# Starting the layer-1 FFN one group earlier and rescheduling its bank hand-offs, low-part pass and output projections

A Trainium2 kernel in raw Bass, reviewed for correctness before it was run.

## The reference

~~~python
import numpy as np
import jax
import jax.numpy as jnp
def _softmax(x, axis=-1):
    return jax.nn.softmax(x, axis=axis)
def _gelu(x):
    return jax.nn.gelu(x, approximate=True)
def _silu(x):
    return jax.nn.silu(x)
def _sigmoid(x):
    return jax.nn.sigmoid(x)
def _layernorm(x, axis=-1, eps=1e-05):
    m = jnp.mean(x, axis=axis, keepdims=True)
    v = jnp.var(x, axis=axis, keepdims=True)
    return (x - m) / jnp.sqrt(v + eps)
def _scatter_add(tgt, idx, src, axis=0):
    return tgt.at[idx].add(src)
def _segment_sum(src, seg, n):
    return jax.ops.segment_sum(src, seg, n)
kernel_name = 'mk_prb_d2_jaxref_r8_40df3d'
def setup_inputs(seed: int=0):
    np.random.seed(seed)
    _w = jnp.asarray
    def _L0_attn_setup():
        import jax, jax.numpy as jnp
        import numpy as np
        STATE_SIZE = 16
        HIDDEN = 256
        DT_RANK = 64
        BATCH = 2
        SEQ = 256
        key = jax.random.key(seed)
        ks = jax.random.split(key, 8)
        scale = lambda fan_in: 1.0 / np.sqrt(fan_in)
        inp = {'input': jax.random.normal(ks[0], (BATCH, SEQ, HIDDEN), dtype=jnp.float32), 'W_dt_in': jax.random.uniform(ks[1], (DT_RANK, HIDDEN), jnp.float32, -scale(HIDDEN), scale(HIDDEN)), 'W_dt_out': jax.random.uniform(ks[2], (HIDDEN, DT_RANK), jnp.float32, -scale(DT_RANK), scale(DT_RANK)), 'b_dt_out': jax.random.uniform(ks[3], (HIDDEN,), jnp.float32, -scale(DT_RANK), scale(DT_RANK)), 'W_B': jax.random.uniform(ks[4], (STATE_SIZE, HIDDEN), jnp.float32, -scale(HIDDEN), scale(HIDDEN)), 'W_C': jax.random.uniform(ks[5], (STATE_SIZE, HIDDEN), jnp.float32, -scale(HIDDEN), scale(HIDDEN)), 'D': jax.random.normal(ks[6], (HIDDEN,), dtype=jnp.float32), 'A_log': jnp.log(jnp.tile(jnp.arange(1, STATE_SIZE + 1, dtype=jnp.float32), (HIDDEN, 1)))}
        return inp
    _L0_attn_in = _L0_attn_setup()
    def _L0_ffn_setup():
        import jax, jax.numpy as jnp
        import numpy as np
        D_MODEL = 256
        D_EXPERT = 1024
        EPS = 1e-08
        def ternary_quant(w):
            scale = jnp.mean(jnp.abs(w)) + EPS
            q = jnp.clip(jnp.round(w / scale), -1.0, 1.0) * scale
            return w + jax.lax.stop_gradient(q - w)
        key = jax.random.key(seed)
        k_x, k_up, k_gate, k_down = jax.random.split(key, 4)
        std_in = 1.0 / np.sqrt(D_MODEL)
        std_exp = 1.0 / np.sqrt(D_EXPERT)
        return {'x': jax.random.normal(k_x, (4, 256, D_MODEL), dtype=jnp.float32), 'W_up': jax.random.normal(k_up, (D_EXPERT, D_MODEL), dtype=jnp.float32) * std_in, 'W_gate': jax.random.normal(k_gate, (D_EXPERT, D_MODEL), dtype=jnp.float32) * std_in, 'W_down': jax.random.normal(k_down, (D_MODEL, D_EXPERT), dtype=jnp.float32) * std_exp}
    _L0_ffn_in = _L0_ffn_setup()
    def _L1_attn_setup():
        import jax, jax.numpy as jnp
        import numpy as np
        D_MODEL = 256
        NUM_HEADS = 16
        D_K = D_MODEL // NUM_HEADS
        def _heads(t, B, S):
            return t.reshape(B, S, NUM_HEADS, D_K).transpose(0, 2, 1, 3)
        key = jax.random.key(seed)
        ks = jax.random.split(key, 9)
        s = 1.0 / np.sqrt(D_MODEL)
        x = jax.random.normal(ks[0], (4, 512, D_MODEL), dtype=jnp.float32)
        wq = jax.random.uniform(ks[1], (D_MODEL, D_MODEL), jnp.float32, -s, s)
        bq = jax.random.uniform(ks[2], (D_MODEL,), jnp.float32, -s, s)
        wk = jax.random.uniform(ks[3], (D_MODEL, D_MODEL), jnp.float32, -s, s)
        bk = jax.random.uniform(ks[4], (D_MODEL,), jnp.float32, -s, s)
        wv = jax.random.uniform(ks[5], (D_MODEL, D_MODEL), jnp.float32, -s, s)
        bv = jax.random.uniform(ks[6], (D_MODEL,), jnp.float32, -s, s)
        wo = jax.random.uniform(ks[7], (D_MODEL, D_MODEL), jnp.float32, -s, s)
        bo = jax.random.uniform(ks[8], (D_MODEL,), jnp.float32, -s, s)
        return {'x': x, 'wq': wq, 'bq': bq, 'wk': wk, 'bk': bk, 'wv': wv, 'bv': bv, 'wo': wo, 'bo': bo}
    _L1_attn_in = _L1_attn_setup()
    def _L1_ffn_setup():
        import jax, jax.numpy as jnp
        import numpy as np
        EPS = 1e-08
        def _quantize(w):
            gamma = jnp.mean(jnp.abs(w))
            return jnp.clip(jnp.round(w / (gamma + EPS)), -1.0, 1.0)
        def _bitlinear(x, w):
            return jnp.matmul(x, _quantize(w).T)
        key = jax.random.key(seed)
        k1, k2, k3, k4 = jax.random.split(key, 4)
        d, h = (256, 704)
        x = jax.random.normal(k1, (4, 256, d), dtype=jnp.float32)
        w1 = jax.random.normal(k2, (h, d), dtype=jnp.float32)
        w2 = jax.random.normal(k3, (h, d), dtype=jnp.float32)
        w3 = jax.random.normal(k4, (d, h), dtype=jnp.float32)
        return {'x': x, 'w1': w1, 'w2': w2, 'w3': w3}
    _L1_ffn_in = _L1_ffn_setup()
    _d = {'L0_attn_input': _L0_attn_in['input'], 'L0_attn_W_dt_in': _L0_attn_in['W_dt_in'], 'L0_attn_W_dt_out': _L0_attn_in['W_dt_out'], 'L0_attn_b_dt_out': _L0_attn_in['b_dt_out'], 'L0_attn_W_B': _L0_attn_in['W_B'], 'L0_attn_W_C': _L0_attn_in['W_C'], 'L0_attn_D': _L0_attn_in['D'], 'L0_attn_A_log': _L0_attn_in['A_log'], 'L0_ffn_W_up': _L0_ffn_in['W_up'], 'L0_ffn_W_gate': _L0_ffn_in['W_gate'], 'L0_ffn_W_down': _L0_ffn_in['W_down'], 'L1_attn_wq': _L1_attn_in['wq'], 'L1_attn_bq': _L1_attn_in['bq'], 'L1_attn_wk': _L1_attn_in['wk'], 'L1_attn_bk': _L1_attn_in['bk'], 'L1_attn_wv': _L1_attn_in['wv'], 'L1_attn_bv': _L1_attn_in['bv'], 'L1_attn_wo': _L1_attn_in['wo'], 'L1_attn_bo': _L1_attn_in['bo'], 'L1_ffn_w1': _L1_ffn_in['w1'], 'L1_ffn_w2': _L1_ffn_in['w2'], 'L1_ffn_w3': _L1_ffn_in['w3']}
    _x0 = _d['L0_attn_input']
    _d['L0_attn_input'] = jax.random.normal(jax.random.fold_in(jax.random.key(seed), 1), (4, 1024, 256), dtype=_x0.dtype)
    del _x0
    return _d
def reference(L0_attn_input, L0_attn_W_dt_in, L0_attn_W_dt_out, L0_attn_b_dt_out, L0_attn_W_B, L0_attn_W_C, L0_attn_D, L0_attn_A_log, L0_ffn_W_up, L0_ffn_W_gate, L0_ffn_W_down, L1_attn_wq, L1_attn_bq, L1_attn_wk, L1_attn_bk, L1_attn_wv, L1_attn_bv, L1_attn_wo, L1_attn_bo, L1_ffn_w1, L1_ffn_w2, L1_ffn_w3):
    def _L0_attn_ref(input, W_dt_in, W_dt_out, b_dt_out, W_B, W_C, D, A_log):
        import jax, jax.numpy as jnp
        import numpy as np
        STATE_SIZE = 16
        HIDDEN = 256
        DT_RANK = 64
        BATCH = 2
        SEQ = 256
        A = -jnp.exp(A_log)
        B = jnp.einsum('bsh,nh->bsn', input, W_B)
        C = jnp.einsum('bsh,nh->bsn', input, W_C)
        dt = jnp.einsum('bsh,rh->bsr', input, W_dt_in)
        dt = jnp.einsum('bsr,hr->bsh', dt, W_dt_out) + b_dt_out
        dt = jax.nn.softplus(dt)
        A_disc = jnp.exp(A[None, None] * dt[..., None])
        B_disc = dt[..., None] * B[:, :, None, :]
        def step(x, t):
            a_t, b_t, c_t, u_t = t
            x = a_t * x + b_t * u_t[..., None]
            y = jnp.einsum('bn,bhn->bh', c_t, x) + D * u_t
            return (x, y)
        xs = (jnp.moveaxis(A_disc, 1, 0), jnp.moveaxis(B_disc, 1, 0), jnp.moveaxis(C, 1, 0), jnp.moveaxis(input, 1, 0))
        x0 = jnp.zeros((input.shape[0], D.shape[0], A_log.shape[1]), dtype=input.dtype)
        _, ys = jax.lax.scan(step, x0, xs)
        return jnp.moveaxis(ys, 0, 1)
    def _L0_ffn_ref(x, W_up, W_gate, W_down):
        import jax, jax.numpy as jnp
        import numpy as np
        D_MODEL = 256
        D_EXPERT = 1024
        EPS = 1e-08
        def ternary_quant(w):
            scale = jnp.mean(jnp.abs(w)) + EPS
            q = jnp.clip(jnp.round(w / scale), -1.0, 1.0) * scale
            return w + jax.lax.stop_gradient(q - w)
        wu = ternary_quant(W_up)
        wg = ternary_quant(W_gate)
        wd = ternary_quant(W_down)
        up = jnp.einsum('bsd,ed->bse', x, wu)
        gate = jnp.einsum('bsd,ed->bse', x, wg)
        hidden = jax.nn.silu(up) * gate
        return jnp.einsum('bse,de->bsd', hidden, wd)
    def _L1_attn_ref(x, wq, bq, wk, bk, wv, bv, wo, bo):
        import jax, jax.numpy as jnp
        import numpy as np
        D_MODEL = 256
        NUM_HEADS = 16
        D_K = D_MODEL // NUM_HEADS
        def _heads(t, B, S):
            return t.reshape(B, S, NUM_HEADS, D_K).transpose(0, 2, 1, 3)
        B, S, _ = x.shape
        Q = _heads(x @ wq.T + bq, B, S)
        K = _heads(x @ wk.T + bk, B, S)
        V = _heads(x @ wv.T + bv, B, S)
        Q = jax.nn.elu(Q) + 1.0
        K = jax.nn.elu(K) + 1.0
        KV = jnp.einsum('bhsd,bhse->bhde', K, V)
        QKV = jnp.einsum('bhsd,bhde->bhse', Q, KV)
        K_sum = jnp.sum(K, axis=-2)
        QK_sum = jnp.einsum('bhsd,bhd->bhs', Q, K_sum)
        out = QKV / (QK_sum[..., None] + 1e-08)
        out = out.transpose(0, 2, 1, 3).reshape(B, S, D_MODEL)
        return out @ wo.T + bo
    def _L1_ffn_ref(x, w1, w2, w3):
        import jax, jax.numpy as jnp
        import numpy as np
        EPS = 1e-08
        def _quantize(w):
            gamma = jnp.mean(jnp.abs(w))
            return jnp.clip(jnp.round(w / (gamma + EPS)), -1.0, 1.0)
        def _bitlinear(x, w):
            return jnp.matmul(x, _quantize(w).T)
        x1 = _bitlinear(x, w1)
        x2 = _bitlinear(x, w2)
        hidden = jax.nn.sigmoid(x1) * x2
        return _bitlinear(hidden, w3)
    x = L0_attn_input
    xn = _layernorm(x, axis=-1)
    x = x + _L0_attn_ref(xn, L0_attn_W_dt_in, L0_attn_W_dt_out, L0_attn_b_dt_out, L0_attn_W_B, L0_attn_W_C, L0_attn_D, L0_attn_A_log) + _L0_ffn_ref(xn, L0_ffn_W_up, L0_ffn_W_gate, L0_ffn_W_down)
    xn = _layernorm(x, axis=-1)
    x = x + _L1_attn_ref(xn, L1_attn_wq, L1_attn_bq, L1_attn_wk, L1_attn_bk, L1_attn_wv, L1_attn_bv, L1_attn_wo, L1_attn_bo) + _L1_ffn_ref(xn, L1_ffn_w1, L1_ffn_w2, L1_ffn_w3)
    return x
_drawn_inputs = setup_inputs
def setup_inputs(seed=0):
    import zlib
    import numpy as np
    out = dict(_drawn_inputs(seed))
    spreads = {}
    factors = {'L1_attn_wq': 64.0,
     'L1_attn_bq': 193.351,
     'L1_attn_wk': 64.0,
     'L1_attn_bk': 200.0,
     'L1_attn_wv': 64.0,
     'L1_attn_bv': 64.0,
     'L1_attn_wo': 54.33,
     'L1_attn_bo': 200.0}
    for name, (base, spread) in spreads.items():
        noise = np.random.default_rng([zlib.crc32(name.encode()), seed]).standard_normal(out[name].shape)
        drawn = base * np.exp(spread * noise) if base else spread * noise
        out[name] = jnp.asarray(drawn.astype(out[name].dtype))
    for name, factor in factors.items():
        out[name] = (out[name] * factor).astype(out[name].dtype)
    return out
~~~

## The kernel before

This version passed the check below.

Parts that the change does not touch are left out, as marked.

~~~python
import concourse.bass as bass
from concourse import mybir
from contextlib import ExitStack
P = 128
NBATCH, T, H = 4, 1024, 256
BLK = 512
NJ = T // BLK
NT = T // P
KC = H // P
NS, RANK = 16, 64
CB, NQ, SB = 32, 4, 4
NSB = NS // SB
UNITS = KC * NSB * NQ
F0, F1 = 1024, 704
FT0, FT1 = F0 // P, -(-F1 // P)
F1_LAST = F1 - (FT1 - 1) * P
HEADS, DK = 16, 16
HPC = HEADS // KC
OW = P + HPC
LN_EPS, Q_EPS, DEN_EPS = 1e-5, 1e-8, 1e-8
X_SCALE = 2.0 ** 11
UP_Q = 2.0 ** -12
W2_Q = 2.0 ** -5
W3_Q = 2.0 ** -7
S0, S1 = NJ * FT0, NJ * FT1
GROUPS = NJ * KC * NSB
UPB = KC * NSB * NQ
UNITS = NJ * UPB
BT = BLK // P
HID0 = 11
RING = 3
PROD = 6
LEAD = 2
RAW1 = FT1 * H
FRONT = {1: 2, 0: 10}
TOKENS_G = (0, 2)
FFN1_G, KV_G, Q_G = 3, 3, 7
ATTEND_G = 9
DOWN_G = 9
OUT_GROUPS = {13: (0,), 14: (1,), 15: (2, 3)}
ADD_OUT = {14: (0,), 15: (1,)}
def at(batch, per_batch, n):
    i, back = batch
    return i * per_batch + (n - back * per_batch)
def slot0(s):
    return s if s < HID0 else s - FT0
def user_before(u, ring):
    if u >= ring:
        return u - ring
    return max(v for v in range(UNITS) if v % ring == u) - UNITS
def wait(engine, semaphore, count):
    if not isinstance(count, int) or count > 0:
        engine.wait_ge(semaphore, count)
def two_layer_kernel(nc, x_tok, x_cm, w_in, w_dt_out, b_dt, d_skip, a_log, w_up, w_gate, w_down,
                     wq, bq, wkv, bkv, wo, bo, w1, w2, w3, ident_in, reduce_in, heads_in, head_of_in, out):
    f32, f16 = mybir.dt.float32, mybir.dt.float16
    ALU, ACT = mybir.AluOpType, mybir.ActivationFunctionType
    with ExitStack() as ctx:
        def sb(name, shape, dt=f32):
            return ctx.enter_context(nc.sbuf_tensor(name, shape, dt))
        def ps(name, shape):
            return ctx.enter_context(nc.psum_tensor(name, shape, f32))
        def sem(name):
            return ctx.enter_context(nc.semaphore(name))
# ... lines 65 to 109 left out
        xh1, xl1 = parts1[:, 0], parts1[:, 1]
        hid1_raw = sb("hid1_raw", [P, S1 * BLK])
        hid1 = hid1_raw[:, :].bitcast(f16).rearrange("p (s w t) -> p s w t", s=S1, w=2)
        x2tok = hid1_raw[:, 0:NT * H].rearrange("p (t h) -> p t h", h=H)
        th1 = sb("th1", [P, 2, BLK])
# ... lines 115 to 162 left out
        xn_tok1 = sem("xn_tok1")
        xnt_ps1 = sem("xnt_ps1"); xh_done1 = sem("xh_done1"); xl_done1 = sem("xl_done1")
        q_ps = sem("q_ps"); qm_done = sem("qm_done"); qe_done = sem("qe_done"); qf_done = sem("qf_done")
        kv_ps = sem("kv_ps"); kv_sb = sem("kv_sb"); km_done = sem("km_done"); ke_done = sem("ke_done")
        kf_done = sem("kf_done"); kv_acc = sem("kv_acc")
        ksum_done = sem("ksum_done"); kvx_done = sem("kvx_done")
        u1_ps = sem("u1_ps"); g1_ps = sem("g1_ps"); th1_done = sem("th1_done")
        r1_done = sem("r1_done"); hi1_done = sem("hi1_done"); lo1_done = sem("lo1_done")
        o_ps = sem("o_ps"); den_done = sem("den_done"); otok_done = sem("otok_done")
        ot_ps = sem("ot_ps"); ot_done = sem("ot_done")
        y2_ps = sem("y2_ps"); out_done = sem("out_done")
        out_dram = [sem(f"out_dram{j}") for j in range(NJ)]
        rstd_self = sem("rstd_self")
        scratch = nc.dram_tensor("bc_scratch", (2 * NS, BLK), f32, kind="Internal").ap()
# ... lines 177 to 179 left out
        def rows1(s):
            return F1_LAST if s % FT1 == FT1 - 1 else P
        @block.sync
        def _(sp):
# ... lines 184 to 206 left out
            def layer0(i, first, last):
                b = (i, 0)
                def count(per_batch, n):
                    return n if first else sp.to_reg(at(b, per_batch, n))
                def tokens(batch, j, transposed):
                    sp.wait_ge(xnt_ps0, transposed)
# ... lines 213 to 273 left out
        def _(act):
            act.wait_ge(w_small, 11 * 16)
            nc.scalar.activation(a_neg[:, :], a_neg[:, :], ACT.Exp).then_inc(aneg_done, 1)
            def magnitudes(layer):
                if layer == 0:
                    act.wait_ge(w_raw0, 3 * 16)
                else:
                    act.wait_ge(w_raw1, 4 * 16)
                    act.wait_ge(raw_tail, 1)
# ... lines 283 to 326 left out
            def body(i, l0, l1, more, first=False):
                b, m = (i, 0), (i, 1)
                fronts = {1: front_steps(b), 0: front_steps((i, -1))}
                def decay_ahead(u):
                    if u + LEAD < UNITS:
                        decay(b, u + LEAD, first)
                    elif more:
                        decay((i, -1), u + LEAD - UNITS)
                def tanh0(s):
# ... lines 336 to 340 left out
                def high0(s):
                    act.wait_ge(r0_done, at(b, S0, s + 1))
                    if s >= HID0 or not first:
                        act.wait_ge(down_ps, at(b, 4, 2 if s >= HID0 else 0 if s >= HID0 - FT0 else -2))
                    nc.scalar.activation(hid0[:, slot0(s), 0, :], th0[:, s % 2, :], ACT.Copy).then_inc(hi0_done, 1)
                def tokens1(p):
# ... lines 347 to 366 left out
                def tanh1(s):
                    act.wait_ge(u1_ps, at(m, S1, s + 1))
                    if s >= 2:
                        act.wait_ge(lo1_done, at(m, S1, s - 1))
                    nc.scalar.activation(th1[0:rows1(s), s % 2, :], pb[0:rows1(s), 0, :], ACT.Tanh).then_inc(th1_done, 1)
                def high1(s):
                    act.wait_ge(r1_done, at(m, S1, s + 1))
                    nc.scalar.activation(hid1[0:rows1(s), s, 0, :], th1[0:rows1(s), s % 2, :], ACT.Copy)\
                        .then_inc(hi1_done, 1)
                def attended(p):
                    act.wait_ge(ot_ps, at(m, 4, p + 1))
                    nc.scalar.activation(qf[:, :, 2 * p * P:(2 * p + 2) * P],
                                         pb[:, 0, :].rearrange("p (c t) -> p c t", c=KC), ACT.Copy)\
                        .then_inc(ot_done, 1)
                def store(n):
                    j, c = n // KC, n % KC
                    act.wait_ge(out_done, at(m, 4, n + 1))
                    act.dma_start(out[m[0] - m[1], c * P:(c + 1) * P, j * BLK:(j + 1) * BLK],
                                  xn1[:, c, j * BLK:(j + 1) * BLK]).then_inc(out_dram[j], 16)
                for g in range(GROUPS):
                    s1 = g - FFN1_G if l1 and 0 <= g - FFN1_G < S1 else None
                    if l0:
                        decay_ahead(4 * g)
# ... lines 390 to 392 left out
                        tanh0(g)
                    if l1:
                        if g == TOKENS_G[0]:
                            tokens1(0)
                            tokens1(1)
                        for j in range(NJ):
                            if g == TOKENS_G[j] + 2:
                                parts1_of(j)
                        for t in range(2 * (g - KV_G - 1), 2 * (g - KV_G)):
                            if 0 <= t < NT:
                                k_feature(t)
                        for n in range(2 * (g - Q_G - 1), 2 * (g - Q_G)):
                            if 0 <= n < 4:
                                q_feature(n)
# ... lines 407 to 413 left out
                    if s1 is not None:
                        high1(s1)
                    if l1 and 0 <= g - ATTEND_G - 1 < NT // 2:
                        attended(g - ATTEND_G - 1)
                    if l0:
                        for j, f in FRONT.items():
                            if (j or more) and g == f + 4:
                                fronts[j][3](j)
                        decay_ahead(4 * g + 3)
                        for j, f in FRONT.items():
                            if (j or more) and g == f + 1:
                                fronts[j][0](j)
                            if (j or more) and g == f + 2:
                                fronts[j][1](j)
                            if (j or more) and g == f + 4:
                                fronts[j][4](j)
                    if l1:
                        if g == TOKENS_G[1]:
                            tokens1(2)
                            tokens1(3)
                        for n in ADD_OUT.get(g, ()):
                            store(n)
                if l1:
                    store(2)
                    store(3)
                    for j in range(NJ):
                        act.wait_ge(out_dram[j], at(m, 32, 32))
            parts0, low, softplus_parts, softplus_exp, softplus_ln = front_steps((0, 0), first=True)
            parts0(0)
            low(0)
            magnitudes(0)
            softplus_parts(0)
            softplus_exp(0)
            softplus_ln(0)
            magnitudes(1)
            act.wait_ge(setup_dve, 2)
            for u in range(LEAD):
                decay((0, 0), u, first=True)
            body(0, True, False, True, first=True)
            with act.Fori(1, NBATCH - 1) as i:
                body(i, True, True, True)
            body(NBATCH - 1, True, True, False)
            body(NBATCH, False, True, False)
        @block.gpsimd
        def _(pool):
# ... lines 459 to 493 left out
            def body(i, l0, l1, more, first=False):
                b, m = (i, 0), (i, 1)
                power, _, _ = front_steps(m, None)
                fronts = {1: front_steps(b, 2 if first else at(b, 4, 1)),
                          0: front_steps((i, -1), 3 if first else at(b, 4, 3))}
                def rstd_of1(j):
                    power(1, slice(j * BT, (j + 1) * BT), agg1, at(m, 2, j + 1), rstd1,
                          at(b, 4, 2 * j if l0 else j - 1))
                def into_state_ahead(u):
                    if u + LEAD < UNITS:
                        into_state(b, u + LEAD, first)
                    elif more:
                        into_state((i, -1), u + LEAD - UNITS)
                def q_sum(n):
                    c, j = n % 2, n // 2
                    pool.wait_ge(qe_done, at(m, 4, n + 1))
                    part = qf[:, c, j * BLK:(j + 1) * BLK]
                    nc.gpsimd.tensor_tensor(out=part, in0=part, in1=q_min[:, n % 2, :], op=ALU.add)\
                        .then_inc(qf_done, 1)
                def low0(b, s):
                    pool.wait_ge(hi0_done, at(b, S0, s + 1))
                    nc.gpsimd.tensor_tensor(out=hid0[:, slot0(s), 1, :], in0=th0[:, s % 2, :],
                                            in1=hid0[:, slot0(s), 0, :], op=ALU.subtract).then_inc(lo0_done, 1)
                def low1(s):
                    rows = rows1(s)
                    pool.wait_ge(hi1_done, at(m, S1, s + 1))
                    nc.gpsimd.tensor_tensor(out=hid1[0:rows, s, 1, :], in0=th1[0:rows, s % 2, :],
                                            in1=hid1[0:rows, s, 0, :], op=ALU.subtract).then_inc(lo1_done, 1)
                for g in range(GROUPS):
                    if l0:
                        into_state_ahead(4 * g)
                    if g == 0 and l1:
                        low0(m, S0 - 1)
                    if l1:
                        for j in range(NJ):
                            if g == TOKENS_G[j] + 1:
                                rstd_of1(j)
                    if l0:
                        into_state_ahead(4 * g + 1)
                        if g:
                            low0(b, g - 1)
                        into_state_ahead(4 * g + 2)
                    if l1 and 0 <= g - 1 - FFN1_G < S1:
                        low1(g - 1 - FFN1_G)
                    if l1:
                        for n in range(2 * (g - Q_G - 1), 2 * (g - Q_G)):
                            if 0 <= n < 4:
                                q_sum(n)
                    if l0:
                        into_state_ahead(4 * g + 3)
                        for j, f in FRONT.items():
                            _, rstd_of0, time_step = fronts[j]
                            if (j or more) and g == f:
                                rstd_of0(j)
                            if (j or more) and g == f + 4:
                                time_step(j)
            _, rstd_of0, time_step = front_steps((0, 0), 1)
            rstd_of0(0)
            time_step(0)
            for u in range(LEAD):
                into_state((0, 0), u, first=True)
            body(0, True, False, True, first=True)
            with pool.Fori(1, NBATCH - 1) as i:
                body(i, True, True, True)
            body(NBATCH - 1, True, True, False)
            body(NBATCH, False, True, False)
        @block.vector
        def _(dve):
# ... lines 562 to 620 left out
            def body(i, l0, l1, more, first=False):
                b, m = (i, 0), (i, 1)
                fronts = {1: front_steps(b), 0: front_steps((i, -1))}
                def unit(u):
# ... lines 625 to 629 left out
                    nc.vector.tensor_tensor_scan(out=xs[:, :], data0=a_ring[:, u % RING, :],
                                                 data1=b_ring[:, u % RING, :],
                                                 initial=carry[:, v:v + 1] if j else 0.0,
                                                 op0=ALU.mult, op1=ALU.add).then_inc(scan_done, 1)
                    if u >= PROD or not first:
# ... lines 635 to 656 left out
                def add_down(b, j, c):
                    dve.wait_ge(down_ps, at(b, 4, 2 * j + c + 1))
                    dve.wait_ge(y_free, at(b, 4, 2 * j + c + 1))
                    if l1 and j == 0:
                        dve.wait_ge(out_done, at(m, 4, c + 1))
                    nc.vector.scalar_tensor_tensor(out=x2[:, c, j * BLK:(j + 1) * BLK], in0=acc[:, c, :],
                                                   scalar=sdown[:, 1:2], in1=xt[:, j, c, :],
                                                   op0=ALU.mult, op1=ALU.add).then_inc(x2_done, 1)
                def low_part1(j):
                    for c in range(KC):
                        cut = slice(j * BLK, (j + 1) * BLK)
                        dve.wait_ge(xh_done1, at(m, 4, 2 * j + c + 1))
                        nc.vector.scalar_tensor_tensor(out=xl1[:, c, cut], in0=pb[:, c, :], scalar=X_SCALE,
                                                       in1=xh1[:, c, cut], op0=ALU.mult, op1=ALU.subtract)\
                            .then_inc(xl_done1, 1)
                def moments1(j):
                    dve.wait_ge(x2_tok, at(m, 4, 2 * j + 2))
# ... lines 674 to 713 left out
                def divide(t):
                    r, half = t % 2, (t + 1) % 2
                    dve.wait_ge(o_ps, at(m, 8, t + 1))
                    bank = pb[:, half, 0:KC * OW].rearrange("p (c w) -> p c w", c=KC)
                    nc.vector.tensor_scalar(den[:, r, 0, :].rearrange("p (c h) -> p c h", c=KC), bank[:, :, P:OW],
                                            DEN_EPS, None, ALU.add).then_inc(den_done, 1)
                    dve.wait_ge(den_done, at(m, 16, 2 * t + 1))
                    nc.vector.reciprocal(den[:, r, 1, :], den[:, r, 0, :]).then_inc(den_done, 1)
                    dve.wait_ge(den_done, at(m, 16, 2 * t + 2))
                    for c in range(KC):
                        last = nc.vector.tensor_tensor(
                            out=otok[:, r, c * P:(c + 1) * P].rearrange("p (h e) -> p h e", e=DK),
                            in0=bank[:, c, 0:P].rearrange("p (h e) -> p h e", e=DK),
                            in1=den[:, r, 1, c * HPC:(c + 1) * HPC].unsqueeze(2).to_broadcast([P, HPC, DK]),
                            op=ALU.mult)
                    last.then_inc(otok_done, 1)
                def gate1(s):
                    rows = rows1(s)
                    slot = th1[0:rows, s % 2, :]
                    dve.wait_ge(th1_done, at(m, S1, s + 1))
                    dve.wait_ge(g1_ps, at(m, S1, s + 1))
                    nc.vector.scalar_tensor_tensor(out=slot, in0=slot, scalar=1.0, in1=pb[0:rows, 1, :],
                                                   op0=ALU.add, op1=ALU.mult).then_inc(r1_done, 1)
                def add_out(n):
                    j, c = n // KC, n % KC
                    cut = slice(j * BLK, (j + 1) * BLK)
                    dve.wait_ge(y2_ps, at(m, 4, n + 1))
                    nc.vector.scalar_tensor_tensor(out=xn1[:, c, cut], in0=pb[:, (n + 1) % 2, :],
                                                   scalar=cols[:, 3, c:c + 1], in1=x2[:, c, cut],
                                                   op0=ALU.add, op1=ALU.add).then_inc(out_done, 1)
                for g in range(GROUPS):
                    s1 = g - FFN1_G if l1 and 0 <= g - FFN1_G < S1 else None
                    if l0:
                        for j, f in FRONT.items():
# ... lines 748 to 750 left out
                        if g and g % 4 == 0:
                            add_y(b, g // 4 - 1)
                    if g == 0 and l1:
                        add_y(m, 3)
                    if l0:
                        gate0(g)
                    if l1:
                        for j in range(NJ):
                            if g == TOKENS_G[j] + 1:
                                moments1(j)
                    if l0:
                        unit(4 * g + 1)
                    if l1:
                        for j in range(NJ):
                            if g == TOKENS_G[j] + 1:
                                normalise1(j)
                            if g == TOKENS_G[j] + 2:
                                low_part1(j)
                        for t in range(2 * (g - KV_G - 1), 2 * (g - KV_G)):
                            if 0 <= t < NT:
                                k_feature(t)
                        if g == KV_G + 5:
                            head_blocks()
                        for n in ADD_OUT.get(g, ()):
                            add_out(n)
                    if s1 is not None:
                        gate1(s1)
                    if l0:
                        unit(4 * g + 2)
                    if l1:
                        for t in range(2 * (g - KV_G), 2 * (g - KV_G) + 2):
                            if 0 <= t < NT:
                                kv_bias(t)
                        for n in range(2 * (g - Q_G), 2 * (g - Q_G) + 2):
                            if 0 <= n < 4:
                                q_minimum(n)
                        if 0 <= g - ATTEND_G < NT // 2:
                            divide(2 * (g - ATTEND_G))
                    if l0:
                        unit(4 * g + 3)
                    if l1 and 0 <= g - ATTEND_G < NT // 2:
                        divide(2 * (g - ATTEND_G) + 1)
                    if l0:
                        for j, f in FRONT.items():
                            if (j or more) and g == f:
                                fronts[j][0](j)
                                fronts[j][1](j)
                        if g == GROUPS - 1:
                            add_down(b, 0, 0)
                            add_down(b, 0, 1)
                    if l1 and g < KC:
                        add_down(m, 1, g)
                if l1:
                    add_out(2)
                    add_out(3)
                    dve.wait_ge(out_done, at(m, 4, 4))
            moments0, normalise0, low_part0 = front_steps((0, 0))
            moments0(0)
            normalise0(0)
            low_part0(0)
            setup()
            thresholds()
            quantise(0, flat(q_up), raw0[:, 0, :], KC * F0, UP_Q)
            quantise(1, flat(q_gate), raw0[:, 1, :], KC * F0, UP_Q)
            quantise(2, flat(q_down), raw0[:, 2, :], KC * F0, 1.0)
            quantise(3, flat(q_w1), raw1[:, 0, 0:KC * F1], KC * F1, UP_Q)
            quantise(4, flat(q_w2), raw1[:, 1, 0:KC * F1], KC * F1, W2_Q)
            quantise(5, flat(q_w3), raw1[:, 2, :], RAW1, W3_Q)
            body(0, True, False, True, first=True)
            with dve.Fori(1, NBATCH - 1) as i:
                body(i, True, True, True)
            body(NBATCH - 1, True, True, False)
            body(NBATCH, False, True, False)
        @block.tensor
        def _(pe):
            mm = nc.tensor.matmul
            def wide(bank, w, f, rows, high, low, done):
                n = 0
                for k in range(KC):
                    for part in (high, low):
                        last = mm(bank[0:rows, :], w[:, k, f * P:f * P + rows], part[k],
                                  start=(n == 0), stop=(n == 2 * KC - 1))
                        n += 1
# ... lines 834 to 860 left out
            def body(i, l0, l1, more, first=False):
                b, m = (i, 0), (i, 1)
                fronts = {1: front_steps(b, b), 0: front_steps((i, -1), b)}
                def gated0(s):
                    j, f = s // FT0, s % FT0
                    high, low_ = [xh0[:, j, k, :] for k in range(KC)], [xl0[:, j, k, :] for k in range(KC)]
                    if s == 0 and first:
                        pe.wait_ge(pre_free, 2)
                    elif s == FRONT[1] + 2:
                        pe.wait_ge(xl_done0, at(b, 4, 4))
                    elif s == FRONT[1] + 3:
                        pe.wait_ge(low_sb, at(b, 2, 2))
                    elif s == FRONT[1] + 4:
                        pe.wait_ge(pre_free, at(b, 4, 4))
                    elif s == FRONT[0] + 2 and more:
                        pe.wait_ge(xl_done0, at(b, 4, 6))
                    elif s == FRONT[0] + 3 and more:
                        pe.wait_ge(low_sb, at(b, 2, 3))
                    elif s == FRONT[0] + 4 and more:
                        pe.wait_ge(pre_free, at(b, 4, 6))
                    else:
                        pe.wait_ge(t1_done, at(b, S0, s))
                    wide(pa[:, 0, :], q_up, f, P, high, low_, u0_ps)
# ... lines 884 to 889 left out
                        mm(y[q * CB:(q + 1) * CB, :], diag_d[:, k % KC, q * CB:(q + 1) * CB], xn0[:, k // KC, k % KC, :],
                           start=True, stop=False, tile_position=(0, q * CB))
                def reduce(b, g):
                    pe.wait_ge(prod_done, at(b, UNITS, 4 * g + 4))
                    for q in range(NQ):
                        last = mm(y[q * CB:(q + 1) * CB, :], reduce_w[:, :], prod[:, (4 * g + q) % PROD, :],
                                  start=False, stop=(g % 4 == 3), tile_position=(0, q * CB))
                    last.then_inc(red_done, 1)
                def down0(b, j, c):
                    if c == 0:
                        pe.wait_ge(lo0_done, at(b, S0, (j + 1) * FT0))
                    if j:
                        pe.wait_ge(x2_done, at(b, 4, c + 1))
                    elif l1:
                        pe.wait_ge(kvx_done, at(m, 1, 1))
                    for f in range(FT0):
                        for w in range(2):
                            last = mm(acc[:, c, :], q_down[:, f, c * P:(c + 1) * P],
                                      hid0[:, slot0(j * FT0 + f), w, :],
                                      start=(f == 0 and w == 0), stop=(f == FT0 - 1 and w == 1))
                    last.then_inc(down_ps, 1)
                def to_tokens(p):
                    pe.wait_ge(x2_done, at(m, 4, 2 if p < 2 else 4))
                    if p == 0:
                        pe.wait_ge(y_free, at(m, 4, 4))
                    if p >= 2:
                        pe.wait_ge(xl_done1, at(m, 4, p - 1))
                    for t in range(2):
                        for c in range(KC):
                            tok = (2 * p + t) * P
                            last = nc.tensor.transpose(pb[:, p % 2, (t * KC + c) * P:(t * KC + c + 1) * P],
                                                       x2[:, c, tok:tok + P], ident[:, :])
                    last.then_inc(x2_ps, 1)
                def to_channels1(j):
                    pe.wait_ge(xn_tok1, at(m, 8, 4 * j + 4))
                    for c in range(KC):
                        if j:
                            pe.wait_ge(kv_sb, at(m, 8, c + 1))
                        for t in range(BT):
                            last = nc.tensor.transpose(pb[:, c, t * P:(t + 1) * P],
                                                       x2tok[:, BT * j + t, c * P:(c + 1) * P], ident[:, :])
                        last.then_inc(xnt_ps1, 1)
                def bank_of_step(bank, g):
                    pe.wait_ge((th1_done, r1_done)[bank], at(m, S1, g - FFN1_G + 1))
                def q_proj(n):
                    c, j = n % 2, n // 2
                    bank_of_step(n % 2, Q_G + n // 2)
                    for k in range(KC):
                        last = mm(pb[:, n % 2, :], wq_sb[:, k, c * P:(c + 1) * P],
                                  xn1[:, k, j * BLK:(j + 1) * BLK], start=(k == 0), stop=(k == KC - 1))
                    last.then_inc(q_ps, 1)
                def kv_proj(t):
                    bank_of_step(t % 2, KV_G + t // 2)
                    for k in range(KC):
                        last = mm(pb[:, t % 2, :], xn1[:, k, t * P:(t + 1) * P], wkv_sb[:, k, :],
                                  start=(k == 0), stop=(k == KC - 1))
                    last.then_inc(kv_ps, 1)
                def kv_sum(t):
                    pe.wait_ge(kf_done, at(m, 8, t + 1))
                    for c in range(KC):
                        last = mm(acc[:, c, 0:P + 1], kf[:, t % 2, c * P:(c + 1) * P], vx[:, t % 2, c, :],
                                  start=(t == 0), stop=(t == NT - 1))
                    last.then_inc(kv_acc, 1)
                def gated1(s):
                    j, f = s // FT1, s % FT1
                    cut = slice(j * BLK, (j + 1) * BLK)
                    high, low_ = [xh1[:, k, cut] for k in range(KC)], [xl1[:, k, cut] for k in range(KC)]
                    g = s + FFN1_G
                    for bank, w, scale_done in ((0, q_w1, u1_ps), (1, q_w2, g1_ps)):
                        if s == 0:
                            pe.wait_ge(x2_tok, at(m, 4, 3 + bank))
                        elif s == 1:
                            pe.wait_ge(xl_done1, at(m, 4, 3 + bank))
                        elif g <= Q_G:
                            pe.wait_ge(kv_sb, at(m, 8, 2 * (g - KV_G) - 1 + bank))
                        elif g <= ATTEND_G:
                            pe.wait_ge(qe_done, at(m, 4, 2 * (g - Q_G) - 1 + bank))
                        elif g <= ATTEND_G + 4:
                            pe.wait_ge(otok_done, at(m, 8, 2 * (g - ATTEND_G) - bank))
                        elif bank == 0:
                            pe.wait_ge(ot_done, at(m, 4, 4))
                        else:
                            pe.wait_ge(out_done, at(m, 4, 1))
                        wide(pb[:, bank, :], w, f, rows1(s), high, low_, scale_done)
                def attend(t):
                    if t == 0:
                        pe.wait_ge(kvx_done, at(m, 1, 1))
                        pe.wait_ge(qf_done, at(m, 4, 4))
                    if t % 2 == 0:
                        pe.wait_ge(r1_done, at(m, S1, ATTEND_G + t // 2 - FFN1_G + 1))
                    elif t == 1:
                        pe.wait_ge(th1_done, at(m, S1, ATTEND_G - FFN1_G + 1))
                    else:
                        pe.wait_ge(ot_done, at(m, 4, t // 2))
                    for c in range(KC):
                        last = mm(pb[:, (t + 1) % 2, c * OW:(c + 1) * OW], qf[:, c, t * P:(t + 1) * P], kvx[:, c, :],
                                  start=True, stop=True)
                    last.then_inc(o_ps, 1)
                def back(p):
                    pe.wait_ge(otok_done, at(m, 8, 2 * p + 2))
                    pe.wait_ge(th1_done, at(m, S1, ATTEND_G + 1 + p - FFN1_G + 1))
                    for c in range(KC):
                        for r in range(2):
                            last = nc.tensor.transpose(pb[:, 0, (c * 2 + r) * P:(c * 2 + r + 1) * P],
                                                       otok[:, r, c * P:(c + 1) * P], ident[:, :])
                    last.then_inc(ot_ps, 1)
                def outputs1(n):
                    j, c = n // KC, n % KC
                    bank, cut = pb[:, (n + 1) % 2, :], slice(j * BLK, (j + 1) * BLK)
                    if c == 0:
                        pe.wait_ge(lo1_done, at(m, S1, (j + 1) * FT1))
                        pe.wait_ge(ot_done, at(m, 4, 2 * j + 2))
                    if n == 0:
                        pe.wait_ge(r1_done, at(m, S1, S1 - 1))
                    elif n == 1:
                        pe.wait_ge(th1_done, at(m, S1, S1))
                    elif n == 2:
                        pe.wait_ge(r1_done, at(m, S1, S1))
                    else:
                        pe.wait_ge(out_done, at(m, 4, 2))
                    for k in range(KC):
                        mm(bank, wo_sb[:, k, c * P:(c + 1) * P], qf[:, k, cut], start=(k == 0), stop=False)
                    for f in range(FT1):
                        rows = rows1(f)
                        for w in range(2):
                            last = mm(bank, q_w3[0:rows, f, c * P:(c + 1) * P],
                                      hid1[0:rows, j * FT1 + f, w, :], start=False, stop=(f == FT1 - 1 and w == 1))
                    last.then_inc(y2_ps, 1)
                for g in range(GROUPS):
                    s1 = g - FFN1_G if l1 and 0 <= g - FFN1_G < S1 else None
                    if l0:
                        gated0(g)
                        if g:
                            if (g - 1) % 4 == 0:
                                skip((g - 1) // 4)
                            reduce(b, g - 1)
                    if g == 0 and l1:
                        reduce(m, GROUPS - 1)
                    if l1 and g < KC:
                        down0(m, 1, g)
                    if l1:
                        if g == TOKENS_G[0]:
                            to_tokens(0)
                            to_tokens(1)
                        for t in range(2 * (g - KV_G - 1), 2 * (g - KV_G)):
                            if 0 <= t < NT:
                                kv_sum(t)
                    if s1 is not None:
                        gated1(s1)
                    if l1:
                        for t in range(2 * (g - KV_G), 2 * (g - KV_G) + 2):
                            if 0 <= t < NT:
                                kv_proj(t)
                        for n in range(2 * (g - Q_G), 2 * (g - Q_G) + 2):
                            if 0 <= n < 4:
                                q_proj(n)
                        if 0 <= g - ATTEND_G - 1 < NT // 2:
                            back(g - ATTEND_G - 1)
                        if 0 <= g - ATTEND_G < NT // 2:
                            attend(2 * (g - ATTEND_G))
                            attend(2 * (g - ATTEND_G) + 1)
                        for n in OUT_GROUPS.get(g, ()):
                            outputs1(n)
                    if l0:
                        if g - DOWN_G in (0, 1):
                            down0(b, 0, g - DOWN_G)
                        for j, f in FRONT.items():
# ... lines 1057 to 1061 left out
                            if (j or more) and g == f + 3:
                                pre(j, g)
                    if l1:
                        for j in range(NJ):
                            if g == TOKENS_G[j] + 1:
                                to_channels1(j)
                        if g == TOKENS_G[1]:
                            to_tokens(2)
                            to_tokens(3)
# ... lines 1071 to 1086 left out
def kernel(**inputs):
# ... lines 1088 to 1114 left out
    args = [nc.dram_tensor(f"in_{k}", v.shape, mybir.dt.from_np(v.dtype), kind="ExternalInput").ap()
            for k, v in arrays.items()]
    out = nc.dram_tensor("out_cm", (NBATCH, H, T), mybir.dt.float32, kind="ExternalOutput").ap()
# ... lines 1118 to 1121 left out
~~~

## The change

The layer-1 gated FFN now begins at group 2 instead of 3, so its twelve steps end at group 13 and the last output projections no longer pile up in group 15. The first step is placed between the channel transposes of the first token half and the token transposes of the second half, and the waits on the two `pb` banks are rewritten for the new neighbours. `outputs1(2)` and `add_out(2)` move one slot earlier. GpSimd's `low1` moves to the head of the group so that the low halves are ready sooner.

~~~diff
--- before.py
+++ after.py
@@ -33,13 +33,13 @@
 LEAD = 2
 RAW1 = FT1 * H
 FRONT = {1: 2, 0: 10}
 TOKENS_G = (0, 2)
-FFN1_G, KV_G, Q_G = 3, 3, 7
+FFN1_G, KV_G, Q_G = 2, 3, 7
 ATTEND_G = 9
 DOWN_G = 9
-OUT_GROUPS = {13: (0,), 14: (1,), 15: (2, 3)}
-ADD_OUT = {14: (0,), 15: (1,)}
+OUT_GROUPS = {13: (0,), 14: (1, 2), 15: (3,)}
+ADD_OUT = {14: (0,), 15: (1, 2)}
 def at(batch, per_batch, n):
     i, back = batch
     return i * per_batch + (n - back * per_batch)
 def slot0(s):
@@ -433,9 +433,8 @@
                             tokens1(3)
                         for n in ADD_OUT.get(g, ()):
                             store(n)
                 if l1:
-                    store(2)
                     store(3)
                     for j in range(NJ):
                         act.wait_ge(out_dram[j], at(m, 32, 32))
             parts0, low, softplus_parts, softplus_exp, softplus_ln = front_steps((0, 0), first=True)
@@ -519,8 +518,10 @@
                     pool.wait_ge(hi1_done, at(m, S1, s + 1))
                     nc.gpsimd.tensor_tensor(out=hid1[0:rows, s, 1, :], in0=th1[0:rows, s % 2, :],
                                             in1=hid1[0:rows, s, 0, :], op=ALU.subtract).then_inc(lo1_done, 1)
                 for g in range(GROUPS):
+                    if l1 and 0 <= g - 1 - FFN1_G < S1:
+                        low1(g - 1 - FFN1_G)
                     if l0:
                         into_state_ahead(4 * g)
                     if g == 0 and l1:
                         low0(m, S0 - 1)
@@ -532,10 +533,8 @@
                         into_state_ahead(4 * g + 1)
                         if g:
                             low0(b, g - 1)
                         into_state_ahead(4 * g + 2)
-                    if l1 and 0 <= g - 1 - FFN1_G < S1:
-                        low1(g - 1 - FFN1_G)
                     if l1:
                         for n in range(2 * (g - Q_G - 1), 2 * (g - Q_G)):
                             if 0 <= n < 4:
                                 q_sum(n)
@@ -800,9 +799,8 @@
                             add_down(b, 0, 1)
                     if l1 and g < KC:
                         add_down(m, 1, g)
                 if l1:
-                    add_out(2)
                     add_out(3)
                     dve.wait_ge(out_done, at(m, 4, 4))
             moments0, normalise0, low_part0 = front_steps((0, 0))
             moments0(0)
@@ -907,14 +905,16 @@
                             last = mm(acc[:, c, :], q_down[:, f, c * P:(c + 1) * P],
                                       hid0[:, slot0(j * FT0 + f), w, :],
                                       start=(f == 0 and w == 0), stop=(f == FT0 - 1 and w == 1))
                     last.then_inc(down_ps, 1)
+                def bank_of_step(bank, g):
+                    pe.wait_ge((th1_done, r1_done)[bank], at(m, S1, g - FFN1_G + 1))
                 def to_tokens(p):
                     pe.wait_ge(x2_done, at(m, 4, 2 if p < 2 else 4))
                     if p == 0:
                         pe.wait_ge(y_free, at(m, 4, 4))
                     if p >= 2:
-                        pe.wait_ge(xl_done1, at(m, 4, p - 1))
+                        bank_of_step(p % 2, TOKENS_G[1])
                     for t in range(2):
                         for c in range(KC):
                             tok = (2 * p + t) * P
                             last = nc.tensor.transpose(pb[:, p % 2, (t * KC + c) * P:(t * KC + c + 1) * P],
@@ -928,10 +928,8 @@
                         for t in range(BT):
                             last = nc.tensor.transpose(pb[:, c, t * P:(t + 1) * P],
                                                        x2tok[:, BT * j + t, c * P:(c + 1) * P], ident[:, :])
                         last.then_inc(xnt_ps1, 1)
-                def bank_of_step(bank, g):
-                    pe.wait_ge((th1_done, r1_done)[bank], at(m, S1, g - FFN1_G + 1))
                 def q_proj(n):
                     c, j = n % 2, n // 2
                     bank_of_step(n % 2, Q_G + n // 2)
                     for k in range(KC):
@@ -955,22 +953,20 @@
                     cut = slice(j * BLK, (j + 1) * BLK)
                     high, low_ = [xh1[:, k, cut] for k in range(KC)], [xl1[:, k, cut] for k in range(KC)]
                     g = s + FFN1_G
                     for bank, w, scale_done in ((0, q_w1, u1_ps), (1, q_w2, g1_ps)):
-                        if s == 0:
+                        if g == TOKENS_G[1]:
+                            pe.wait_ge(xl_done1, at(m, 4, 1 + bank))
+                        elif g == TOKENS_G[1] + 1:
                             pe.wait_ge(x2_tok, at(m, 4, 3 + bank))
-                        elif s == 1:
+                        elif g == TOKENS_G[1] + 2:
                             pe.wait_ge(xl_done1, at(m, 4, 3 + bank))
                         elif g <= Q_G:
                             pe.wait_ge(kv_sb, at(m, 8, 2 * (g - KV_G) - 1 + bank))
                         elif g <= ATTEND_G:
                             pe.wait_ge(qe_done, at(m, 4, 2 * (g - Q_G) - 1 + bank))
-                        elif g <= ATTEND_G + 4:
+                        else:
                             pe.wait_ge(otok_done, at(m, 8, 2 * (g - ATTEND_G) - bank))
-                        elif bank == 0:
-                            pe.wait_ge(ot_done, at(m, 4, 4))
-                        else:
-                            pe.wait_ge(out_done, at(m, 4, 1))
                         wide(pb[:, bank, :], w, f, rows1(s), high, low_, scale_done)
                 def attend(t):
                     if t == 0:
                         pe.wait_ge(kvx_done, at(m, 1, 1))
@@ -997,17 +993,14 @@
                     j, c = n // KC, n % KC
                     bank, cut = pb[:, (n + 1) % 2, :], slice(j * BLK, (j + 1) * BLK)
                     if c == 0:
                         pe.wait_ge(lo1_done, at(m, S1, (j + 1) * FT1))
-                        pe.wait_ge(ot_done, at(m, 4, 2 * j + 2))
+                    if n < 2:
+                        pe.wait_ge(ot_done, at(m, 4, 2 * n + 2))
                     if n == 0:
-                        pe.wait_ge(r1_done, at(m, S1, S1 - 1))
-                    elif n == 1:
-                        pe.wait_ge(th1_done, at(m, S1, S1))
-                    elif n == 2:
                         pe.wait_ge(r1_done, at(m, S1, S1))
-                    else:
-                        pe.wait_ge(out_done, at(m, 4, 2))
+                    elif n >= 2:
+                        pe.wait_ge(out_done, at(m, 4, n - 1))
                     for k in range(KC):
                         mm(bank, wo_sb[:, k, c * P:(c + 1) * P], qf[:, k, cut], start=(k == 0), stop=False)
                     for f in range(FT1):
                         rows = rows1(f)
~~~

## The check

The check is the build for the chip, then a run in the instruction-level simulator with its race detector on. The run must end, and the outputs must be finite and agree with the reference within bounds. The ways it can end:

A. it passes
B. a data race: two accesses to the same memory (SBUF, PSUM or DRAM) that nothing orders, a PSUM bank conflict among them
C. a semaphore race: a wait that different increments can meet, or an increment or clear that is not ordered with a wait and can change what the wait sees
D. deadlock or hang: instructions wait on each other for ever, whether the build finds the cycle, the simulator stops, or the run times out
E. NaN or inf turns up in an output or on the way
F. wrong values: finite, but they differ from the reference by more than the check allows
G. a read of memory that was never written or still holds another tile's data, or an access out of bounds
H. the build refuses the kernel: no space, an operand or instruction that the hardware rules do not allow, or a check of the builder such as low-precision accumulation
I. the chip stops the program with an error

## The review, before the run

The PE order on `pb` for layer 1 is now:
- g=0: `to_tokens(0)`, `to_tokens(1)`
- g=1: `to_channels1(0)`
- g=2: `gated1(0)`, `to_tokens(2)`, `to_tokens(3)`
- g=3: `gated1(1)`, `kv_proj(0)`, `kv_proj(1)`, `to_channels1(1)`
- g=4: `gated1(2)`, and so on until `gated1(11)` at g=13

**Least trusted: `gated1(0)` at g=2.** Its wait is `pe.wait_ge(xl_done1, at(m, 4, 1 + bank))`, so bank 0 starts at count 1. As a bank-release wait this is right, because `low_part1(0)` with c=0 has then finished reading `pb[:, 0]`.

The same step also consumes data. `wide` loops `for k in range(KC): for part in (high, low)`, so the bank-0 call reads `xh1[:, 0]`, `xl1[:, 0]`, `xh1[:, 1]` and `xl1[:, 1]` over columns 0:512. `xl1[:, 1, 0:512]` is written by the c=1 trip of `low_part1(0)`, which raises `xl_done1` to 2. PE waits for 2 only before bank 1, after all four bank-0 matmuls have issued.

Nothing else supplies the missing edge:
- In the old code `to_tokens(3)` waited for `xl_done1` ≥ 2 at g=2, ahead of `gated1(0)` at g=3. That wait now comes later and has become `bank_of_step`.
- `gated0(2)` waits on `t1_done` from earlier work. `reduce(b, 1)` waits for products of units up to 7. On DVE both `gate0(2)` and unit 7 come before `low_part1(0)`, so neither orders its c=1 write.
- `body(NBATCH, False, True, False)` has no layer-0 work, so PE goes from `to_channels1(0)` straight to this wait.

`xh1[:, 1]` looks equally exposed. DVE's c=0 trip waits only for the first `xh_done1`, and ACT's second write is implied only by the second `xl_done1`. In time, the k=1 low matmul follows about three 512-column matmuls after count 1. DVE's c=1 pass over 512 PSUM elements takes a similar time, so a real overlap is plausible. A happens-before detector flags it whatever the timing.

**Checked and found ordered:**
- `to_tokens(2)` and `to_tokens(3)`: `bank_of_step(p % 2, 2)` waits for `th1_done` ≥ 1 and `r1_done` ≥ 1, the readers of step 0.
- `gated1(1)` waits for `x2_tok` ≥ 3 and 4, the copies out of banks 0 and 1. `gated1(2)` waits for `xl_done1` ≥ 3 and 4 after `to_channels1(1)`.
- g=5..7 wait for `kv_sb` 3/4, 5/6 and 7/8. g=8 and 9 wait for `qe_done` 1/2 and 3/4. g=10..13 wait for `otok_done` 2/1 through 8/7. Each matches the bank's previous reader.
- `x2tok` aliases `hid1` slots 0–3. Slots 0 and 1 hold the first half, consumed at g=1. `high1(2)` is reached only through `gated1(2)` after `xl_done1` ≥ 4, so `to_channels1(1)` has finished reading.
- `outputs1(0)` uses bank 1 after `r1_done` ≥ 12. `outputs1(1)` uses bank 0 after `ot_done` ≥ 4. `outputs1(2)` and `outputs1(3)` follow `out_done` 1 and 2. `qf` columns need `ot_done` 2 and 4, both covered.
- `add_out` and `store` still run four times each, in order 0..3. `out_dram[j]` still gains 32 per batch.
- `low1(s)` runs at g=3..14, twelve times. At the head of g it needs `high1` of g-1, which depends on DVE work through unit 4(g-1)+1, already fed by GpSimd. No cycle appears.
- `outputs1(2)` at g=14 waits for `add_out(0)` at DVE g=14, which needs only `outputs1(0)` from g=13.

No shapes, dtypes or allocations change, so a build refusal is unlikely. If the unordered read came early on the first batch it could show as stale or unwritten data, but the missing order is the primary fault.

Chances: A 6%, B 86%, C 1%, D 2%, E 1%, F 2%, G 2%, H 0%, I 0%.

Forecast: B.

## The result

The version failed with a data race.

~~~text
RaceCondition: Single-core race (core 0)
READ(wide1) without proper synchronization with prior op WRITE(wide1) which is Activation instruction #164, but this READ is only synchronized with Activation instructions through #162.
Prior Instruction I-1065 : ACT Activation out=[dt.float16@wide1_set+9216:[[12288, 128], [1, 512]]] in=[dt.float32@pb_set+512:[[1024, 128], [1, 512]], 0, 2048, 0] func=ActivationFunctionType.Copy  update:S[xh_done1]++1
Current Instruction I-7127 :  PE Matmult out=[dt.float32@pb_set:[[1024, 128], [1, 512]]] in=[dt.float16@wide1_set+9216:[[12288, 128], [1, 512]], dt.float16@q_w1_set+704:[[1408, 128], [1, 128]]] start_tensor_calc=False stop_tensor_calc=False tile_size=(128, 128) tile_position=(0, 0) 
~~~

## The repair

A later version passed the same check. Against the failing version:

~~~diff
--- before.py
+++ after.py
@@ -949,19 +949,19 @@
                                   start=(t == 0), stop=(t == NT - 1))
                     last.then_inc(kv_acc, 1)
                 def gated1(s):
                     j, f = s // FT1, s % FT1
                     cut = slice(j * BLK, (j + 1) * BLK)
                     high, low_ = [xh1[:, k, cut] for k in range(KC)], [xl1[:, k, cut] for k in range(KC)]
                     g = s + FFN1_G
                     for bank, w, scale_done in ((0, q_w1, u1_ps), (1, q_w2, g1_ps)):
                         if g == TOKENS_G[1]:
-                            pe.wait_ge(xl_done1, at(m, 4, 1 + bank))
+                            pe.wait_ge(xl_done1, at(m, 4, 2))
                         elif g == TOKENS_G[1] + 1:
                             pe.wait_ge(x2_tok, at(m, 4, 3 + bank))
                         elif g == TOKENS_G[1] + 2:
                             pe.wait_ge(xl_done1, at(m, 4, 3 + bank))
                         elif g <= Q_G:
                             pe.wait_ge(kv_sb, at(m, 8, 2 * (g - KV_G) - 1 + bank))
                         elif g <= ATTEND_G:
                             pe.wait_ge(qe_done, at(m, 4, 2 * (g - Q_G) - 1 + bank))
                         else:
~~~

## Why

The fault is one wait in `gated1`, at the new first step:

`if g == TOKENS_G[1]: pe.wait_ge(xl_done1, at(m, 4, 1 + bank))`

With `FFN1_G` changed from 3 to 2, step s=0 falls in group 2, which is `TOKENS_G[1]`. For bank 0 PE therefore waits only for the first `xl_done1` of the batch. That count says that `low_part1(0)` has finished its c=0 trip, so `pb` bank 0 is free to overwrite. As a bank release it is right.

The step also needs data. Its `wide` call runs `for k in range(KC)` over `for part in (high, low)`. The four bank-0 matmuls read `xh1[:, 0]`, `xl1[:, 0]`, `xh1[:, 1]`, `xl1[:, 1]`, in that order, over columns 0:512. The first two are covered: `low_part1` writes `xl1[:, 0]` and itself waited for `xh_done1` at count 1. The k=1 parts belong to the c=1 trip, which `xl_done1` at count 1 does not cover.

The message fits the third matmul:
- The output is `pb_set` at offset 0, so bank 0.
- The weight is `q_w1_set+704`. Each `q_w1` row holds 1408 elements, two chunks of 704, so this is k=1 with f=0.
- `start_tensor_calc=False stop_tensor_calc=False` excludes the first and last of the four matmuls.
- The moving operand, `wide1_set+9216` over 512 columns, is exactly what the ACT copy out of `pb_set+512` (bank 1, so c=1) wrote with `update:S[xh_done1]++1`.

So PE reads `xh1[:, 1]` with nothing ordering it after ACT's second high-part copy. `xl1[:, 1]`, read by the next matmul, lacks an order against DVE in the same way. The run stopped at the earlier read, so the tool shows no line for it.

Before the change the data order was there as a side effect. `to_tokens(3)`, at group 2, waited for `xl_done1` at `p - 1`, which is 2, and `gated1(0)` came a group later. The change moved the consumer ahead of `to_tokens(3)` and replaced that wait with `bank_of_step`.

The repair changes the wait to `pe.wait_ge(xl_done1, at(m, 4, 2))` for both banks. Count 2 means that DVE has written `xl1[:, 1]`. DVE's c=1 trip first waits for `xh_done1` at count 2, so ACT's write of `xh1[:, 1]` is ordered by the same wait. Both k=1 reads are covered. This is a real edge from producer to consumer, so it cures the fault. For bank 1 the value is unchanged, since 1 + 1 was already 2.

The repair is that one line. The new `bank_of_step` waits, the earlier `low1`, the moved `outputs1(2)` and `add_out(2)` and the rewritten output waits all stay, and the repaired version passed. None of them had to be undone to cure the fault.

The printed evidence does not show what Activation #162 and #163 are, because the body of `parts1_of` is left out. It also does not show whether any value came out wrong.

## On a chip

Harm on a chip is likely possible: the Trainium skill's architecture overview calls unsynchronised concurrent access to the same memory by independent engines a real hazard, and here PE could multiply old `xh1[:, 1]` or `xl1[:, 1]` bytes and give wrong layer-1 FFN values. Whether PE would actually get ahead depends on timing. No chip run is shown.

## The review in hindsight

The review was right in letter and cause. The deciding step was to read `pe.wait_ge(xl_done1, at(m, 4, 1 + bank))` twice, once as a bank release and once as a data wait, and to list all four operands that `wide` reads for bank 0. It then looked for another edge and found that the old one had come from `to_tokens(3)`.

Its emphasis was slightly off. It led with `xl1[:, 1]` and the DVE write, and gave `xh1[:, 1]` as "looks equally exposed". In PE order the high part of k=1 is read before the low part, so the first report names ACT's write of `xh1[:, 1]`. The timing argument about "three 512-column matmuls" therefore concerns the second unordered read, not the reported one.

## What to carry to other kernels

When a step moves earlier, list separately what its wait must release and what data it must have ready; one count may be right for the bank and too small for the operands. A per-chunk count such as 1 + bank does not cover, for any bank but the last, a contraction that reads every chunk for each output bank. Before a wait is replaced or moved behind a consumer, check which later reads were relying on it as a side effect.
